# A change to a kernel

A Trainium2 kernel in Tile for eight cores. Each change is traced through the code before it is run; then its result is given, and at the end why.

## The inputs

From the reference program:

~~~python
kernel_name = 'mk_seq_preln_d2_jaxref_r8_e9e58f'
~~~

The reference program's inputs, by name, type and shape, before any split over the cores:

~~~text
L0_attn_x: bfloat16 [16, 256, 128]
L0_attn_Wq: bfloat16 [128, 128]
L0_attn_bq: bfloat16 [128]
L0_attn_Wk: bfloat16 [128, 128]
L0_attn_bk: bfloat16 [128]
L0_attn_Wv: bfloat16 [128, 128]
L0_attn_bv: bfloat16 [128]
L0_attn_Wg: bfloat16 [128, 128]
L0_attn_bg: bfloat16 [128]
L0_attn_Wo: bfloat16 [128, 128]
L0_attn_bo: bfloat16 [128]
L0_attn_gamma: bfloat16 [128]
L0_attn_beta: bfloat16 [128]
L0_ffn_gate_w: bfloat16 [128, 64]
L0_ffn_gate_b: bfloat16 [64]
L0_ffn_w1: bfloat16 [64, 128, 512]
L0_ffn_b1: bfloat16 [64, 512]
L0_ffn_w2: bfloat16 [64, 512, 128]
L0_ffn_b2: bfloat16 [64, 128]
L1_attn_W_kv_down: bfloat16 [128, 128]
L1_attn_W_k_up: bfloat16 [128, 128]
L1_attn_W_v_up: bfloat16 [128, 128]
L1_attn_W_q: bfloat16 [128, 128]
L1_attn_W_q_rope: bfloat16 [128, 32]
L1_attn_W_k_rope: bfloat16 [128, 32]
L1_attn_W_o: bfloat16 [128, 128]
L1_ffn_Wr: bfloat16 [8, 128]
L1_ffn_W1: bfloat16 [8, 512, 128]
L1_ffn_W2: bfloat16 [8, 128, 256]
~~~

## The kernel

This version passes the check below. Parts that the changes do not touch are left out, as marked.

~~~python
import numpy as np
import ml_dtypes
import concourse.tile as tile
import concourse.bass as bass
from concourse import mybir
BF = mybir.dt.bfloat16
H = mybir.dt.float16
I32 = mybir.dt.int32
F = mybir.dt.float32
U32 = mybir.dt.uint32
ACT = mybir.ActivationFunctionType
ALU = mybir.AluOpType
# ... lines 13 to 26 left out
def _tables():
# ... lines 28 to 33 left out
    parts["M1"] = np.where(p[None, :] > p[:, None], -1e30, 0.0)
    parts["M2"] = np.where(p[:, None] > p[None, :], -1e30, 0.0)
# ... lines 36 to 38 left out
    for h in SMALL:
        if h == 0:
            gm.append((s == t).astype(np.float64))
        else:
            gm.append(((s // (2 * h) == t // (2 * h)) & (s % (2 * h) < h) & (t % (2 * h) >= h)).astype(np.float64))
# ... lines 44 to 54 left out
    parts["iota"] = np.broadcast_to(np.arange(64.0), (128, 64))
# ... lines 56 to 63 left out
    for k, v in parts.items():
        order[k] = (off, v.shape[1])
        off += v.shape[1]
        arrs.append(v)
# ... lines 68 to 70 left out
    fp["base"] = np.broadcast_to(512.0 * (eg // 8) + 256.0 * (eg % 2) + (eg % 8) // 2 - 3.0, (128, 64))
    r = p % 64
    hm = np.zeros((128, 4))
    for hh in range(4):
        hm[:, hh] = np.where(r < 32, (r // 8 == hh), 1.0)
    fp["hm"] = hm
# ... lines 77 to 87 left out
    for k, v in fp.items():
        forder[k] = (off, v.shape[1])
        off += v.shape[1]
        farrs.append(v)
    ft = np.concatenate(farrs, axis=1).astype(np.float32)
    sel = (np.arange(8)[None, :] < np.arange(8)[:, None]).astype(np.float32)
    hb = np.repeat(hm[:, :, None], 256, axis=2).reshape(128, 1024).astype(np.float16)
    hneg = -hb
    return bt, order, ft, forder, sel, hb, hneg
def kernel(tc, ins, outs):
    nc = tc.nc
    V, S, G, T, D = nc.vector, nc.scalar, nc.gpsimd, nc.tensor, nc.sync
# ... lines 100 to 105 left out
    with tc.sbuf_pool(name="sb", bufs=1) as sb, \
         tc.sbuf_pool(name="wk", bufs=2) as wk, \
         tc.psum_pool(name="pa", bufs=8) as pa, \
         tc.tile_pool(name="dr", bufs=1, space=bass.MemoryType.DRAM) as dr:
        def b1(name, dt=F, n=512):
            return pa.tile([128, n], dt, name=name, tag="b1")
        def mm(out, lhsT, rhs, start=True, stop=True, **kw):
            return T.matmul(out, lhsT=lhsT, rhs=rhs, start=start, stop=stop, skip_group_check=True, **kw)
# ... lines 114 to 124 left out
        def load_col(k, eng=D):
            t = sb.tile([128, 1], BF, name="c_" + k)
            eng.dma_start(out=t[:], in_=ins[k][:].unsqueeze(1))
            return t
        def load_row(k, eng=D):
            n = ins[k].shape[-1]
            t = sb.tile([1, n], BF, name="r_" + k)
            eng.dma_start(out=t[:], in_=ins[k][:].unsqueeze(0))
# ... lines 133 to 174 left out
        Wo1 = load_w("L1_attn_W_o")
# ... lines 176 to 183 left out
        HB = sb.tile([128, 4, 256], H, name="HB")
        D.dma_start(out=HB[:].rearrange("p h k -> p (h k)"), in_=hb_d[:, :])
        KMG = [sb.tile([128, 2, 2, 4, 256], H, name=f"KMG{b}") for b in range(2)]
        for b in range(2):
            for i in range(2):
                for xy in range(2):
                    o_ = slice(64 - 64 * i, 128 - 64 * i)
                    D.dma_start(out=KMG[b][o_, i, xy].rearrange("p h k -> p (h k)"), in_=hn_d[o_, :])
# ... lines 192 to 196 left out
        def warm(func, src):
            S.activation(wsink[:], src, func)
        warm(ACT.Sigmoid, mhalf[0:1, 0:1])
        identH = sb.tile([128, 128], H, name="identH")
        identF = sb.tile([128, 128], F, name="identF")
        def stats(src, name, tiles=(0, 1, 2, 3), off=0):
            nt = len(tiles)
            st = wk.tile([128, nt, 6], F, name=name + "_st", tag=f"st{nt}")
            mv = sb.tile([128, nt, 2], F, name=name + "_mv")
            rs = sb.tile([128, nt], F, name=name + "_rs")
            for j, c in enumerate(tiles):
                V.bn_stats(out=st[:, j, :], in_=src[:, c, :])
            for j in range(nt):
                V.bn_aggr(out=mv[:, j, :], in_=st[:, j, :])
            V.tensor_scalar(out=rs[:], in0=mv[:, :, 1], scalar1=1e-5, scalar2=None, op0=ALU.add)
            G.tensor_tensor(out=rs[:], in0=rs[:], in1=mhalf[:, 0:nt], op=ALU.pow)
            return mv, rs
        def norm1(dst, src, mv, rs, j):
            V.tensor_scalar(out=dst, in0=src, scalar1=mv[:, j, 0:1], scalar2=rs[:, j:j + 1], op0=ALU.subtract, op1=ALU.mult)
        def transpose2(dst, src2, name, eng=None):
            p = pa.tile([128, 256], H, name=name + "_p", tag="b1")
            for c in range(2):
                T.transpose(p[:, c * 128:(c + 1) * 128], src2[:, c, :], identH[:])
            (eng or S.copy)(dst, p[:])
        QKL_ = sb.tile([128, 5120], H, name="QKL", tag="big")
        QKL = QKL_[:].rearrange("p (l z t) -> p l z t", l=5, z=2)
        for li in range(3):
            G.memset(QKL[:, li], 0.0)
# ... lines 225 to 229 left out
        mv0, rs0 = stats(xs, "ln0")
        V.tensor_copy(identH[:], ident)
# ... lines 232 to 242 left out
        G.tensor_tensor(out=xnbo[:], in0=xn[:], in1=bo[:].unsqueeze(1).broadcast_to([128, 4, 128]), op=ALU.add)
# ... lines 244 to 253 left out
        V.tensor_scalar(out=QK[:, 1, :], in0=pk[:], scalar1=bk[:], scalar2=None, op0=ALU.add)
        pv = b1("pv")
        mm(pv[:], ones[0:1, :], bv[:].unsqueeze(1).broadcast_to([1, 4, 128]), True, False)
# ... lines 257 to 259 left out
        def halves(ap, h):
            return ap.rearrange("p (n two h) -> p n two h", two=2, h=h)
        psm = [b1(f"psm{z}", n=384) for z in range(2)]
        msk = [sb.tile([128, 3, 128], H, name=f"msk{z}") for z in range(2)]
        def small(h):
            li = SMALL.index(h)
            pv_ = psm[li // 3][:].rearrange("p (l c t) -> p l c t", l=3, c=4)
            for b in range(16):
                i, c = b % 4, b // 4
                sl = slice(32 * b, 32 * b + 32)
                kk = QK[:, 1, sl] if h <= 1 else QKL[:, li - 1, 1, sl]
                qq = QK[:, 0, sl] if h == 0 else QKL[:, li - 1, 0, sl]
                mm(pv_[32 * i:32 * i + 32, li % 3, c, :], kk, qq, tile_position=(0, 32 * i))
        def mask3(z):
            gm = C("gm").rearrange("p (z l t) -> p z l t", z=2, l=3)[:, z].unsqueeze(2).broadcast_to([128, 3, 4, 32])
            V.tensor_tensor(out=msk[z][:].rearrange("p l (c t) -> p l c t", c=4),
                            in0=psm[z][:].rearrange("p (l c t) -> p l c t", l=3, c=4), in1=gm, op=ALU.mult)
# ... lines 277 to 279 left out
        for h in [1, 2, 4, 8, 16, 32, 64, 128]:
# ... lines 281 to 291 left out
            if h < 128:
                nx = RS2 if h == 1 else wk.tile([128, 2, 512], F, name=f"RS{2 * h}", tag="RS", bufs=3)
                nR, nS = halves(nx[:, 0, :], h), halves(nx[:, 1, :], h)
                V.tensor_tensor(out=nR[:, :, 1, :], in0=R_[:, :, 1, :], in1=R_[:, :, 0, h - 1:h].broadcast_to([128, nb, h]), op=ALU.mult)
                S.copy(nR[:, :, 0, :], R_[:, :, 0, :])
                if h == 1:
                    S.copy(nS[:, :, 0, :], R_[:, :, 1, :])
                else:
                    V.tensor_tensor(out=nS[:, :, 0, :], in0=S_[:, :, 0, :], in1=R_[:, :, 1, h - 1:h].broadcast_to([128, nb, h]), op=ALU.mult)
                    S.copy(nS[:, :, 1, :], S_[:, :, 1, :])
            if h > 1:
                G.tensor_tensor(out=halves(Kd, h)[:, :, 0, :], in0=k_[:, :, 0, :], in1=S_[:, :, 0, :], op=ALU.mult)
            qe = G if h in (4, 16, 64) else V
            qe.tensor_tensor(out=halves(Qd, h)[:, :, 1, :], in0=q_[:, :, 1, :], in1=R_[:, :, 1, :], op=ALU.mult)
            if h == 1:
                S.copy(vsb[:].rearrange("p c d -> p (c d)"), pv[:])
            if h <= 16:
                small(h)
            if h == 4:
                mask3(0)
                ba = sb.tile([128, 128], H, name="ba")
                V.tensor_tensor(out=ba[:], in0=msk[0][:, 0, :], in1=msk[0][:, 1, :], op=ALU.add)
                V.tensor_tensor(out=ba[:], in0=ba[:], in1=msk[0][:, 2, :], op=ALU.add)
# ... lines 315 to 318 left out
        V.tensor_tensor(out=bb[:], in0=msk[1][:, 0, :], in1=msk[1][:, 1, :], op=ALU.add)
        V.tensor_tensor(out=ba[:], in0=ba[:], in1=msk[1][:, 2, :], op=ALU.add)
        bav, bbv = (t[:].rearrange("p (c t) -> p c t", c=4) for t in (ba, bb))
        for i in range(4):
            r_ = slice(32 * i, 32 * i + 32)
            V.tensor_tensor(out=ATd[r_, :, r_], in0=bav[r_], in1=bbv[r_], op=ALU.add)
# ... lines 325 to 333 left out
        S.mul(ATd[0:32, :, 32:64], pbv[0:32, :, 32:64], 0.125)
        S.mul(ATd[64:96, :, 96:128], pbv[64:96, :, 96:128], 0.125)
        S.mul(ATd[0:64, :, 64:128], pbv[0:64, :, 64:128], 0.125)
# ... lines 337 to 340 left out
        S.mul(ATx[:].rearrange("p a b -> p (a b)"), px[:, 0:256], 0.125)
# ... lines 342 to 345 left out
        for a in range(2):
            po = b1(f"po{a}", n=256)
            for c in (2 * a, 2 * a + 1):
                cs = slice((c % 2) * 128, (c % 2) * 128 + 128)
# ... lines 350 to 352 left out
            hs = slice(256 * a, 256 * a + 256)
            S.mul(oT[:, hs], po[:], 0.125)
# ... lines 355 to 357 left out
            V.scalar_tensor_tensor(out=y[:, 2 * a:2 * a + 2].rearrange("p c d -> p (c d)"), in0=py[:], scalar=64.0,
                                   in1=xnbo[:, 2 * a:2 * a + 2].rearrange("p c d -> p (c d)"), op0=ALU.mult, op1=ALU.add)
        ln1 = []
        for a in range(2):
            tl = (2 * a, 2 * a + 1)
            mv, rs = stats(y, f"ln1{a}", tl)
            ln1.append(rs)
            for j, c in enumerate(tl):
                V.scalar_tensor_tensor(out=yt[:, c, :], in0=y[:, c, :], scalar=mv[:, j, 0:1], in1=gam[:], op0=ALU.subtract, op1=ALU.mult)
# ... lines 367 to 372 left out
        G.tensor_tensor(out=xpb[:], in0=xs[:], in1=bet[:].unsqueeze(1).broadcast_to([128, 4, 128]), op=ALU.add)
        plgs = []
        for a in range(2):
            plg = b1(f"plg{a}", n=128)
            mm(plg[:], ones[0:1, :], gb[:].unsqueeze(1).broadcast_to([1, 2, 64]), True, False)
            plgs.append(plg)
        for a in range(2):
            tl = (2 * a, 2 * a + 1)
            for j, c in enumerate(tl):
                V.scalar_tensor_tensor(out=x1[:, c, :], in0=yt[:, c, :], scalar=ln1[a][:, j:j + 1], in1=xpb[:, c, :], op0=ALU.mult, op1=ALU.add)
            mv, rs = stats(x1, f"ln2{a}", tl)
            for j, c in enumerate(tl):
                norm1(x2b[:, c, :], x1[:, c, :], mv, rs, j)
            transpose2(x2T[:, 256 * a:256 * a + 256], x2b[:, 2 * a:2 * a + 2, :], f"x2T{a}")
            plg = plgs[a]
            for j, c in enumerate(tl):
                mm(plg[:, j * 64:(j + 1) * 64], x2T[:, c * 128:(c + 1) * 128], gw[:], False, j == 1)
            for j, c in enumerate(tl):
                V.max(out=mx[:, c, :], in_=plg[:, j * 64:(j + 1) * 64])
            V.tensor_tensor(out=Mk[:, :, 2 * a:2 * a + 2, :].rearrange("p s c e -> p c s e"), in0=plg[:].rearrange("p (c s e) -> p c s e", c=2, e=8),
                            in1=mx[:, 2 * a:2 * a + 2, 2:3].unsqueeze(2).broadcast_to([128, 2, 8, 8]), op=ALU.is_ge)
            S.copy(lg[:, 2 * a:2 * a + 2, :].rearrange("p c e -> p (c e)"), plg[:])
# ... lines 395 to 401 left out
        pt = pa.tile([128, 512], BF, name="pt", tag="b1")
        T.transpose(pt[:, 0:128], Wd[:], ident)
        T.transpose(pt[:, 128:136], Wr[:], ident[0:8, 0:8])
        WdT = sb.tile([128, 136], BF, name="WdT")
        S.copy(WdT[:], pt[:, 0:136])
# ... lines 407 to 411 left out
        S.copy(WKV[:], pc[:, 0:288])
        ptw = pa.tile([128, 1024], BF, name="ptw", tag="b1")
        for c in range(4):
            T.transpose(ptw[:, c * 128:(c + 1) * 128], w1f[:, c, :], ident)
        for c in range(2):
            T.transpose(ptw[:, 512 + c * 128:512 + (c + 1) * 128], w2f[:, c * 128:(c + 1) * 128], ident)
        WTm = sb.tile([128, 768], BF, name="WTm")
        S.copy(WTm[:], ptw[:, 0:768])
        WE = sb.tile([128, 8, 768], BF, name="WE")
# ... lines 421 to 423 left out
        with tc.collective(replica_groups=GROUPS, shared_outs=[xall[:], Mall[:], call[:], WE[:]], sems=4) as cc:
# ... lines 425 to 429 left out
            i3 = cc.remote_dma_broadcast_einops(WE[:], WTm[:], remote_sem=s3, repeat="R p f -> S p R f")
# ... lines 431 to 433 left out
            cc.wait_inc(s3, i3, acquire=[WE[:]])
# ... lines 435 to 437 left out
        for z in range(2):
# ... lines 439 to 443 left out
            S.copy(Wb[:, 4 * z:4 * z + 4], pwv[0:32])
# ... lines 445 to 448 left out
        V.tensor_tensor(out=SE[:, 1, :], in0=pp[0:32, :], in1=tot[:], op=ALU.add)
        Pb = sb.tile([32, 8], BF, name="Pb")
        V.tensor_scalar(out=Pb[:], in0=SE[:, 0, :], scalar1=100.0, scalar2=None, op0=ALU.min)
        AB = sb.tile([32, 2, 8, 64], BF, name="AB", tag="s2d")
        iota32 = C("iota", 32).unsqueeze(1).broadcast_to([32, 8, 64])
        for z in range(2):
            V.tensor_tensor(out=AB[:, z], in0=iota32, in1=SE[:, z].unsqueeze(2).broadcast_to([32, 8, 64]), op=ALU.is_ge)
        och = sb.tile([32, 8, 64], BF, name="och")
        V.tensor_tensor(out=och[:], in0=AB[:, 0], in1=AB[:, 1], op=ALU.subtract)
        pG = b1("pG")
        for e in range(8):
            mm(pG[:, 64 * e:64 * e + 64], Wb[:, e, :], och[:, e, :], True, False)
            mm(pG[:, 64 * e:64 * e + 64], Pb[:, e:e + 1].broadcast_to([32, 128]), och[:, e, :], False, True)
        Lt = sb.tile([128, 8, 64], BF, name="Lt")
        V.tensor_tensor(out=Lt[:], in0=pG[:].rearrange("p (e s) -> p e s", e=8),
                        in1=C("iota").unsqueeze(1).broadcast_to([128, 8, 64]), op=ALU.is_le)
# ... lines 465 to 475 left out
        V.tensor_scalar(out=tix[:], in0=pr[:], scalar1=4095.0, scalar2=None, op0=ALU.min)
        xg = sb.tile([128, 4, 128], H, name="xg")
        xrows = xall[:].rearrange("r p c d -> (r p c) d")
        for j in range(4):
            G.indirect_dma_start(out=xg[:, j, :], out_offset=None, in_=xrows,
# ... lines 481 to 485 left out
        mm(pcu[:], selh[:].broadcast_to([8, 128]), call[:].unsqueeze(1).broadcast_to([8, 4, 64]), True, False)
# ... lines 487 to 493 left out
        V.tensor_tensor(out=dl[:], in0=mx3[:, 0:3], in1=mx3[:, 0:1].broadcast_to([128, 3, 4]), op=ALU.subtract)
# ... lines 495 to 500 left out
        for q in range(4):
            ph = b1(f"ph{q}")
            mm(ph[:], eb1[:], ident[0:32, 8 * q:8 * q + 8].unsqueeze(2).broadcast_to([32, 8, 64]), True, False)
            phs.append(ph)
        def second(j):
            js = slice(128 * j, 128 * j + 128)
# ... lines 507 to 512 left out
            V.tensor_copy(ysb[:, js], pyy[:])
        with tc.manual_schedule(engines={mybir.EngineType.PE}):
            for j in range(4):
                js = slice(128 * j, 128 * j + 128)
                pxj = pa.tile([128, 128], H, name="pxj", tag="b1")
                T.transpose(pxj[:], xg[:, j, :], identH[:])
                V.tensor_copy(xbT[:, js], pxj[:])
                if j >= 2:
                    second(j - 2)
                for jj in range(8):
                    e, hc = 2 * j + jj // 4, jj % 4
                    mm(phs[j][:, 64 * jj:64 * jj + 64], ew1[:, e, hc * 128:(hc + 1) * 128], xbT[:, 64 * e:64 * e + 64], False, jj == 7)
                S.activation(hT[:, 8 * j:8 * j + 8, :].rearrange("p a b -> p (a b)"), phs[j][:], ACT.Gelu)
            second(2)
            second(3)
        yall = dr.tile([8, 128, 4, 128], H, name="yall")
        yv = yall[:].rearrange("r p c d -> p r (c d)")
        with tc.collective(replica_groups=GROUPS, shared_outs=[yall[:]], sems=1) as cc:
            (s0,) = cc.sems
            inc = 0
            for z in range(2):
                zs = slice(256 * z, 256 * z + 256)
                inc += cc.remote_dma_broadcast_einops(yv[:, :, zs], ysb[:, zs], remote_sem=s0, repeat="R p f -> S p R f")
            cc.wait_inc(s0, inc, acquire=[yall[:]])
        warm(ACT.Exp, ysb[0:1, 511:512])
        vld = sb.tile([128, 4, 64], F, name="vld")
        V.tensor_scalar(out=vld[:].rearrange("p c e -> p (c e)"), in0=pcu[:], scalar1=64.5, scalar2=None, op0=ALU.is_le)
        slot = sb.tile([128, 4, 64], F, name="slot")
        V.tensor_scalar(out=slot[:].rearrange("p c e -> p (c e)"), in0=pcu[:], scalar1=4.0, scalar2=None, op0=ALU.mult)
        V.tensor_tensor(out=slot[:], in0=slot[:], in1=CF("base").unsqueeze(1).broadcast_to([128, 4, 64]), op=ALU.add)
        V.tensor_tensor(out=slot[:], in0=slot[:], in1=vld[:], op=ALU.mult)
        oh = sb.tile([128, 3, 4, 64], F, name="oh")
        for k in range(3):
            V.tensor_tensor(out=oh[:, k], in0=lg[:], in1=mx[:, :, k:k + 1].broadcast_to([128, 4, 64]), op=ALU.is_equal)
            V.tensor_tensor(out=oh[:, k], in0=oh[:, k], in1=slot[:], op=ALU.mult)
        rix = sb.tile([128, 3, 4], F, name="rix")
        V.tensor_reduce(out=rix[:], in_=oh[:], op=ALU.add, axis=AX.X)
        gv = sb.tile([128, 3, 4], F, name="gv")
        V.tensor_scalar(out=gv[:], in0=rix[:], scalar1=0.5, scalar2=None, op0=ALU.is_ge)
        rixu = sb.tile([128, 3, 4], U32, name="rixu")
        V.tensor_scalar(out=rixu[:], in0=rix[:], scalar1=-1.0, scalar2=0.0, op0=ALU.add, op1=ALU.max)
        om = sb.tile([128, 3, 4], F, name="om")
        V.tensor_scalar(out=om[:], in0=sg[:], scalar1=-1.0, scalar2=1.0, op0=ALU.mult, op1=ALU.add)
        V.reciprocal(out=om[:], in_=om[:])
        V.tensor_tensor(out=sg[:], in0=sg[:], in1=om[:], op=ALU.mult)
        sm = sb.tile([128, 4], F, name="sm")
        V.tensor_reduce(out=sm[:], in_=sg[:].rearrange("p k c -> p c k"), op=ALU.add, axis=AX.X)
        V.reciprocal(out=sm[:], in_=sm[:])
        V.tensor_tensor(out=gv[:], in0=gv[:], in1=sg[:], op=ALU.mult)
        V.tensor_tensor(out=gv[:], in0=gv[:], in1=sm[:].unsqueeze(1).broadcast_to([128, 3, 4]), op=ALU.mult)
        WP = sb.tile([128, 6, 128], H, name="WP")
        V.memset(WP[:, 4:6, :], 0.0)
        def wp(lo, hi):
            return WP[:, lo:hi, :].rearrange("p x (i s) -> p x i s", i=2)
        for lo, wm, wr in ((0, Wq1[:], Wqr[:]), (2, WKV[:, 0:128], WKV[:, 256:288])):
            S.copy(wp(lo, lo + 2)[:, :, :, 0:32], wm.rearrange("p (x i s) -> p x i s", x=2, i=2))
            S.copy(wp(lo, lo + 2)[:, :, :, 32:64], wr.unsqueeze(1).unsqueeze(1).broadcast_to([128, 2, 2, 32]))
            z = 4 + lo // 2
            S.copy(wp(z, z + 1)[:, 0, :, 48:64], wr[:, 0:16].unsqueeze(1).broadcast_to([128, 2, 16]))
            S.mul(wp(z, z + 1)[:, 0, :, 32:48], wr[:, 16:32].unsqueeze(1).broadcast_to([128, 2, 16]), -1.0)
        V.tensor_copy(identF[:], ident)
        yrows = yall[:].rearrange("r p c d -> (r p c) d")
        x2 = sb.tile([128, 4, 128], F, name="x2", tag="s2a")
        ygs = {}
        def fetch(c):
            ygs[c] = sb.tile([128, 3, 128], H, name=f"yg{c}")
            for k in range(3):
                G.indirect_dma_start(out=ygs[c][:, k, :], out_offset=None, in_=yrows,
                                     in_offset=bass.IndirectOffsetOnAxis(ap=rixu[:, k, c:c + 1], axis=0))
        def combine(c):
            for k in range(3):
                V.scalar_tensor_tensor(out=x2[:, c, :], in0=ygs[c][:, k, :], scalar=gv[:, k, c:c + 1],
                                       in1=(x1 if k == 0 else x2)[:, c, :], op0=ALU.mult, op1=ALU.add)
        NB = 2
        SC = float(1.0 / np.sqrt(40.0))
        x3 = sb.tile([128, 4, 128], F, name="x3", tag="s2b")
        okm = sb.tile([128, 2, 2, 16], BF, name="okm")
        QG = [sb.tile([128, 2, 2, 256], H, name=f"QG{b}") for b in range(NB)]
        KX = [sb.tile([128, 2, 256], H, name=f"KX{b}") for b in range(NB)]
        va = [sb.tile([128, 2, 16, 9], H, name=f"va{b}") for b in range(NB)]
# ... lines 593 to 666 stand in the diff
        def scores(b, items):
            for kt, xy, i in items:
                nq = 2 - kt
                n = 4 // nq
                w = wtile(kt, xy, i)
                for z in range(nq):
                    ps_ = b1("st")
                    o = ps_[:].rearrange("p (h q) -> p h q", h=n)
                    mm(o[:, :, 0:128], ident, C("M2").unsqueeze(1).broadcast_to([128, n, 128]), True, False)
                    for g in range(n):
                        mm(o[:, g, :], KMG[b][:, i, xy, n * z + g, kt * 128:kt * 128 + 128], QG[b][:, i, xy, kt * 128:256], False, True)
                    S.activation(w[:, n * z:n * z + n, :], o, ACT.Exp, scale=SC)
                WT[b][kt, xy, i] = w
        def attend_max(b):
            NEG = wk.tile([128, 2, 128], BF, name="NEG", tag="NEG")
            NMT = wk.tile([128, 2, 128], BF, name="NMT", tag="NMT")
            V.memset(NEG[:], 0.0)
            for qt in range(2):
                for xy, i in GRP:
                    rows = slice(64 * i, 64 * i + 64)
                    co = 64 * i + 4 * xy
                    for kt in range(qt + 1):
                        ps_ = b1("sc")
                        o = ps_[:].rearrange("p (h k) -> p h k", h=4)
                        diag = kt == qt
                        mm(o, QG[b][rows, i, xy, qt * 128:qt * 128 + 128], KMG[b][rows, i, xy, :, kt * 128:kt * 128 + 128], True, not diag,
                           tile_position=(64 * i, 0))
                        if diag:
                            mm(o, ident, C("M1").unsqueeze(1).broadcast_to([128, 4, 128]), False, True)
                        n4 = wk.tile([128, 4], F, name=f"n4{kt}", tag=f"n4{kt}")
                        V.tensor_reduce(out=n4[:], in_=o, op=ALU.max, axis=AX.X, negate=True)
                        if kt == 0:
                            first = n4
                    if qt == 0:
                        V.tensor_copy(NEG[:, qt, co:co + 4], n4[:])
                    else:
                        V.tensor_tensor(out=NEG[:, qt, co:co + 4], in0=n4[:], in1=first[:], op=ALU.min)
                pn = pa.tile([128, 128], BF, name="pn", tag="b1")
                T.transpose(pn[:], NEG[:, qt, :], ident)
                V.tensor_copy(NMT[:, qt, :], pn[:])
            Wt = {}
            for kt in range(2):
                for xy, i in GRP:
                    rows = slice(64 * i, 64 * i + 64)
                    tp = (64 * i, 0)
                    nq = 2 - kt
                    w = wtile(kt, xy, i)
                    for qi in range(nq):
                        qt = kt + qi
                        ps_ = b1("st")
                        o = ps_[:].rearrange("p (h q) -> p h q", h=4)
                        diag = qt == kt
                        if diag:
                            mm(o, ident, C("M2").unsqueeze(1).broadcast_to([128, 4, 128]), True, False)
                        for hh in range(4):
                            col = 64 * i + 4 * xy + hh
                            mm(o[:, hh, :], KMG[b][rows, i, xy, hh, kt * 128:kt * 128 + 128], QG[b][rows, i, xy, qt * 128:qt * 128 + 128],
                               (not diag) and hh == 0, False, tile_position=tp)
# ... lines 725 to 735 stand in the diff
            xt = sb.tile([128, 256], H, name=f"x4T{b}{tag}")
            transpose2(xt[:], xh, f"x4T{b}{tag}")
# ... lines 738 to 743 stand in the diff
            for j in range(2):
# ... lines 745 to 758 stand in the diff
            for j in range(2):
# ... lines 760 to 810 stand in the diff
            okf = sb.tile([1, 1], F, name=f"okf{b}")
            V.tensor_reduce(out=okf[:], in_=pok[0:1, :], op=ALU.add, axis=AX.X)
            oki = sb.tile([1, 1], I32, name=f"oki{b}")
            V.tensor_copy(oki[:], okf[:])
            return oki
        def fallback(b, oki):
# ... lines 817 to 823 stand in the diff
            oall = ob[:, 2048 * b:2048 * b + 2048].rearrange("p (r f) -> p r f", r=8)
            with tc.collective(replica_groups=GROUPS, shared_outs=[oall], sems=1) as cc:
                (s0,) = cc.sems
# ... lines 827 to 857 stand in the diff
~~~

## The check

Each version is built for the chip and then run in the instruction-level simulator with its race detector on. The run must end, and the outputs must be finite and agree with the reference within bounds. A version can fail by a data race, a semaphore race, a deadlock, NaN or inf, wrong values, a read of memory that it has not written, or a refusal by the build. The simulator fills memory that was never written with NaN and refuses most reads of bytes that still belong to an earlier tile. Tile gives a tile its slot at its first write; tiles of one tag take their slots in the order in which the code first writes them, while other ready work may be reordered; a deadlock over slots is found when the kernel is built.

## Change 1, to the kernel above

~~~diff
--- before.py
+++ after.py
@@ -593,74 +593,86 @@
         for b in range(NB):
             V.memset(va[b][:, :, :, 8:9], 1.0)
         hm = CF("hm")
-        def project(b):
-            tl = (2 * b, 2 * b + 1)
-            mv, rs = stats(x2, f"ln3{b}", tl)
+        lnx = {}
+        def proj_stats(b):
+            lnx[b] = stats(x2, f"ln3{b}", (2 * b, 2 * b + 1))
+        prj = {}
+        def proj_pe(b):
+            mv, rs = lnx[b]
             xh = sb.tile([128, 2, 128], H, name=f"x3h{b}")
             for j in range(2):
                 norm1(xh[:, j, :], x2[:, 2 * b + j, :], mv, rs, j)
             xt = sb.tile([128, 256], H, name=f"x3T{b}")
             transpose2(xt[:], xh, f"x3T{b}")
-            p1 = [b1("p1k"), b1("p1q")]
-            for w in (2, 3, 0, 1):
-                mm(p1[0 if w >= 2 else 1][:, (w % 2) * 256:(w % 2 + 1) * 256], WP[:, w, :], xt[:])
-            p2 = b1("p2")
+            pk_, p2, pq_ = b1("p1k"), b1("p2"), b1("p1q")
+            for w in range(2):
+                mm(pk_[:, w * 256:(w + 1) * 256], WP[:, 2 + w, :], xt[:])
             for w in range(2):
                 mm(p2[:, w * 256:(w + 1) * 256], WP[:, 4 + w, :], xt[:])
+            for w in range(2):
+                mm(pq_[:, w * 256:(w + 1) * 256], WP[:, w, :], xt[:])
             pv1 = b1("pv1", n=256)
             for qt in range(2):
                 mm(pv1[:, qt * 128:(qt + 1) * 128], xt[:, qt * 128:(qt + 1) * 128], WKV[:, 128:256])
+            S.copy(va[b][:, :, :, 0:8], pv1[:].rearrange("p (c h d) -> p c h d", c=2, d=8))
+            prj[b] = (pk_, p2, pq_)
+        def proj_rot(b):
+            pk_, p2, pq_ = prj[b]
             t1 = sb.tile([128, 4, 256], H, name=f"t1{b}")
             r2 = sb.tile([128, 2, 256], H, name=f"r2{b}")
             cosb = CF("cos").unsqueeze(1).broadcast_to([128, 2, 256])
-            V.tensor_tensor(out=t1[:, 2:4], in0=p1[0][:].rearrange("p (w t) -> p w t", w=2), in1=cosb, op=ALU.mult)
+            V.tensor_tensor(out=t1[:, 2:4], in0=pk_[:].rearrange("p (w t) -> p w t", w=2), in1=cosb, op=ALU.mult)
             V.tensor_tensor(out=r2[:], in0=p2[:].rearrange("p (w t) -> p w t", w=2),
                             in1=CF("sin").unsqueeze(1).broadcast_to([128, 2, 256]), op=ALU.mult)
             V.tensor_tensor(out=KX[b][:], in0=t1[:, 2:4], in1=r2[:, 1:2].broadcast_to([128, 2, 256]), op=ALU.add)
-            V.tensor_tensor(out=t1[:, 0:2], in0=p1[1][:].rearrange("p (w t) -> p w t", w=2), in1=cosb, op=ALU.mult)
+            hi = slice(64, 128)
             if b == 0:
                 for hh in range(4):
-                    S.mul(KMG[b][64:128, 1, :, hh, :], KX[b][64:128], hm[64:128, hh:hh + 1])
+                    S.mul(KMG[b][hi, 1, :, hh, :], KX[b][hi], hm[hi, hh:hh + 1])
             else:
-                for xy in range(2):
-                    G.tensor_tensor(out=KMG[b][64:128, 1, xy], in0=KX[b][64:128, xy].unsqueeze(1).broadcast_to([64, 4, 256]), in1=HB[64:128], op=ALU.mult)
-            for i in range(2):
-                rw = slice(64 * i, 64 * i + 64)
-                V.tensor_tensor(out=QG[b][rw, i], in0=t1[rw, 0:2], in1=r2[rw, 0:1].broadcast_to([64, 2, 256]), op=ALU.add)
-            for xy in range(2):
-                V.tensor_tensor(out=KMG[b][0:64, 0, xy], in0=KX[b][0:64, xy].unsqueeze(1).broadcast_to([64, 4, 256]), in1=HB[0:64], op=ALU.mult)
-            for i in range(2):
+                G.tensor_tensor(out=KMG[b][hi, 1, 0], in0=KX[b][hi, 0].unsqueeze(1).broadcast_to([64, 4, 256]), in1=HB[hi], op=ALU.mult)
+                for hh in range(4):
+                    S.mul(KMG[b][hi, 1, 1, hh, :], KX[b][hi, 1], hm[hi, hh:hh + 1])
+            V.tensor_tensor(out=t1[:, 0:2], in0=pq_[:].rearrange("p (w t) -> p w t", w=2), in1=cosb, op=ALU.mult)
+            def qrow(i):
                 rw = slice(64 * i, 64 * i + 64)
                 ot = slice(64 - 64 * i, 128 - 64 * i)
+                V.tensor_tensor(out=QG[b][rw, i], in0=t1[rw, 0:2], in1=r2[rw, 0:1].broadcast_to([64, 2, 256]), op=ALU.add)
                 V.tensor_tensor(out=QG[b][ot, i], in0=QG[b][rw, i], in1=KX[b][rw], op=ALU.mult)
-            S.copy(va[b][:, :, :, 0:8], pv1[:].rearrange("p (c h d) -> p c h d", c=2, d=8))
+            def kmask(xy):
+                V.tensor_tensor(out=KMG[b][0:64, 0, xy], in0=KX[b][0:64, xy].unsqueeze(1).broadcast_to([64, 4, 256]), in1=HB[0:64], op=ALU.mult)
+            qrow(0)
+            kmask(0)
+            kmask(1)
+            qrow(1)
         GRP = [(xy, i) for i in range(2) for xy in range(2)]
-        def mix(b, Wt, check):
-            for qt in range(2):
-                c = 2 * b + qt
-                pav = b1("pav", n=144)
-                pv_ = pav[:].rearrange("p (h d) -> p h d", d=9)
-                for xy, i in GRP:
-                    for hh in range(4):
-                        h = 8 * xy + 4 * i + hh
-                        for kt in range(qt + 1):
-                            qo = (qt - kt) * 128
-                            mm(pv_[:, h, :], Wt[kt, xy, i][:, hh, qo:qo + 128], va[b][:, kt, h, :], kt == 0, kt == qt)
-                rc = wk.tile([128, 16], F, name="rc", tag="rc")
-                V.reciprocal(out=rc[:], in_=pv_[:, :, 8])
-                at = wk.tile([128, 16, 8], H, name="at", tag="at")
-                V.tensor_tensor(out=at[:], in0=pv_[:, :, 0:8], in1=rc[:].unsqueeze(2).broadcast_to([128, 16, 8]), op=ALU.mult)
-                if check:
-                    ok1 = wk.tile([128, 16], F, name="ok1", tag="ok1")
-                    V.tensor_scalar(out=ok1[:], in0=rc[:], scalar1=1e30, scalar2=None, op0=ALU.is_le)
-                    V.scalar_tensor_tensor(out=okm[:, b, qt], in0=pv_[:, :, 8], scalar=1e30, in1=ok1[:], op0=ALU.is_le, op1=ALU.mult)
-                pat = pa.tile([128, 128], H, name="pat", tag="b1")
-                T.transpose(pat[:], at[:].rearrange("p h d -> p (h d)"), identH[:])
-                atT = wk.tile([128, 128], H, name="atT", tag="atT")
-                S.copy(atT[:], pat[:])
-                pz = b1("pz", n=128)
-                mm(pz[:], atT[:], Wo1[:])
-                V.tensor_tensor(out=x3[:, c, :], in0=pz[:], in1=x2[:, c, :], op=ALU.add)
+        def mix_av(b, qt, Wt, check):
+            pav = b1("pav", n=144)
+            pv_ = pav[:].rearrange("p (h d) -> p h d", d=9)
+            for xy, i in GRP:
+                for hh in range(4):
+                    h = 8 * xy + 4 * i + hh
+                    for kt in range(qt + 1):
+                        qo = (qt - kt) * 128
+                        mm(pv_[:, h, :], Wt[kt, xy, i][:, hh, qo:qo + 128], va[b][:, kt, h, :], kt == 0, kt == qt)
+            rc = wk.tile([128, 16], F, name="rc", tag="rc")
+            V.reciprocal(out=rc[:], in_=pv_[:, :, 8])
+            at = wk.tile([128, 16, 8], H, name="at", tag="at")
+            V.tensor_tensor(out=at[:], in0=pv_[:, :, 0:8], in1=rc[:].unsqueeze(2).broadcast_to([128, 16, 8]), op=ALU.mult)
+            if check:
+                ok1 = wk.tile([128, 16], F, name="ok1", tag="ok1")
+                V.tensor_scalar(out=ok1[:], in0=rc[:], scalar1=1e30, scalar2=None, op0=ALU.is_le)
+                V.scalar_tensor_tensor(out=okm[:, b, qt], in0=pv_[:, :, 8], scalar=1e30, in1=ok1[:], op0=ALU.is_le, op1=ALU.mult)
+            return at
+        def mix_out(b, qt, at):
+            c = 2 * b + qt
+            pat = pa.tile([128, 128], H, name="pat", tag="b1")
+            T.transpose(pat[:], at[:].rearrange("p h d -> p (h d)"), identH[:])
+            atT = wk.tile([128, 128], H, name="atT", tag="atT")
+            S.copy(atT[:], pat[:])
+            pz = b1("pz", n=128)
+            mm(pz[:], atT[:], Wo1[:])
+            V.tensor_tensor(out=x3[:, c, :], in0=pz[:], in1=x2[:, c, :], op=ALU.add)
         def wtile(kt, xy, i):
             return wk.tile([128, 4, (2 - kt) * 128], BF, name=f"w{kt}{xy}{i}", tag=f"w{kt}{xy}{i}")
         WT = [{}, {}]
@@ -725,11 +737,13 @@
                             mm(o[:, hh, :], ident[rows, col:col + 1].broadcast_to([64, 128]), NMT[rows, qt, :], False, hh == 3, tile_position=tp)
                         S.activation(w[:, :, qi * 128:qi * 128 + 128], o, ACT.Exp, scale=SC)
                     Wt[kt, xy, i] = w
-            mix(b, Wt, False)
+            for qt in range(2):
+                mix_out(b, qt, mix_av(b, qt, Wt, False))
         xo = sb.tile([128, 4, 128], BF, name="xo")
-        def ffn_head(b, tag, tanh):
-            tl = (2 * b, 2 * b + 1)
-            mv, rs = stats(x3, f"ln4{b}{tag}", tl)
+        def ffn_norm(b, tag):
+            return stats(x3, f"ln4{b}{tag}", (2 * b, 2 * b + 1))
+        def ffn_in(b, tag, ms):
+            mv, rs = ms
             xh = sb.tile([128, 2, 128], H, name=f"x4h{b}{tag}")
             for j in range(2):
                 norm1(xh[:, j, :], x3[:, 2 * b + j, :], mv, rs, j)
@@ -738,6 +752,8 @@
             pl = b1("pl", n=16)
             for j in range(2):
                 mm(pl[:, j * 8:(j + 1) * 8], xt[:, j * 128:(j + 1) * 128], WdT[:, 128:136])
+            return xt, pl
+        def ffn_route(xt, pl):
             l4 = wk.tile([128, 2, 8], F, name="l4", tag="l4")
             V.tensor_copy(l4[:].rearrange("p c e -> p (c e)"), pl[:])
             m4 = wk.tile([128, 2, 8], F, name="m4", tag="m4")
@@ -745,14 +761,14 @@
                 V.max(out=m4[:, j, :], in_=l4[:, j, :])
             mid = wk.tile([128, 2, 1], F, name="mid", tag="mid")
             V.tensor_tensor(out=mid[:], in0=m4[:, :, 0:1], in1=m4[:, :, 1:2], op=ALU.add)
+            k4 = wk.tile([128, 2, 8], F, name="k4", tag="k4")
+            V.tensor_tensor(out=k4[:], in0=l4[:], in1=m4[:, :, 1:2].broadcast_to([128, 2, 8]), op=ALU.is_ge)
             d4 = wk.tile([128, 2, 8], F, name="d4", tag="d4")
             for j in range(2):
                 V.scalar_tensor_tensor(out=d4[:, j, :], in0=mid[:, j, :].broadcast_to([128, 8]), scalar=-0.5, in1=l4[:, j, :], op0=ALU.mult, op1=ALU.add)
             e4 = wk.tile([128, 2, 8], F, name="e4", tag="e4")
             S.activation(e4[:], d4[:], ACT.Tanh)
-            k4 = wk.tile([128, 2, 8], F, name="k4", tag="k4")
-            V.tensor_tensor(out=k4[:], in0=l4[:], in1=m4[:, :, 1:2].broadcast_to([128, 2, 8]), op=ALU.is_ge)
-            V.tensor_scalar(out=k4[:], in0=k4[:], scalar1=0.25 if tanh else 0.5, scalar2=None, op0=ALU.mult)
+            V.tensor_scalar(out=k4[:], in0=k4[:], scalar1=0.5, scalar2=None, op0=ALU.mult)
             g4 = wk.tile([128, 2, 8], H, name="g4", tag="g4")
             V.scalar_tensor_tensor(out=g4[:], in0=e4[:], scalar=1.0, in1=k4[:], op0=ALU.add, op1=ALU.mult)
             pg4 = pa.tile([128, 256], H, name="pg4", tag="b1")
@@ -760,51 +776,57 @@
                 T.transpose(pg4[0:8, j * 128:(j + 1) * 128], g4[:, j, :], identH[:])
             gT = wk.tile([8, 256], H, name="gT", tag="gT")
             V.tensor_copy(gT[:], pg4[0:8, :])
-            xws = []
-            for e2 in range(4):
-                pw4 = b1("pw4")
-                xw = wk.tile([128, 2, 256], H, name="xw", tag=f"xw{e2}", bufs=2)
-                for z in range(2):
-                    e = 2 * e2 + z
-                    mm(pw4[:, 256 * z:256 * z + 256], identH[0:8, e:e + 1].broadcast_to([8, 128]), gT[:])
-                xb2 = xt[:].unsqueeze(1).broadcast_to([128, 2, 256])
-                if e2 < 2:
-                    V.tensor_tensor(out=xw[:], in0=xb2, in1=pw4[:].rearrange("p (z t) -> p z t", z=2), op=ALU.mult)
-                else:
-                    gB = wk.tile([128, 2, 256], H, name="gB", tag="gB")
-                    S.copy(gB[:].rearrange("p z t -> p (z t)"), pw4[:])
-                    G.tensor_tensor(out=xw[:], in0=xb2, in1=gB[:], op=ALU.mult)
-                xws.append(xw)
-            return xt, xws, tanh
-        def ffn_body(b, xt, xws, tanh):
+            return gT
+        def ffn_gate(xt, gT, e2):
+            pw4 = b1("pw4")
+            xw = wk.tile([128, 2, 256], H, name="xw", tag=f"xw{e2}", bufs=2)
+            for z in range(2):
+                e = 2 * e2 + z
+                mm(pw4[:, 256 * z:256 * z + 256], identH[0:8, e:e + 1].broadcast_to([8, 128]), gT[:])
+            V.tensor_tensor(out=xw[:], in0=xt[:].unsqueeze(1).broadcast_to([128, 2, 256]), in1=pw4[:].rearrange("p (z t) -> p z t", z=2), op=ALU.mult)
+            return xw
+        def ffn_acc(b):
             po4 = b1("po4", n=256)
             mm(po4[:], C("zero", 1), ones[0:1, :].unsqueeze(1).broadcast_to([1, 2, 128]), True, False)
             for j in range(2):
                 sel = identF[:].rearrange("p (m two) -> p two m", two=2)[:, j, :]
                 for t in range(2):
                     mm(po4[64 * t:64 * t + 64, j * 128:(j + 1) * 128], sel, x3[:, 2 * b + t, :], False, False, tile_position=(0, 64 * t))
+            return po4
+        def ffn_up(e, xt, xws, tanh):
+            pgt = b1("pgt")
+            pvl = b1("pvl")
+            for f in range(2):
+                mm(pgt[:, f * 256:(f + 1) * 256], WE[:, e, 256 + f * 128:256 + (f + 1) * 128], xt[:])
+            for f in range(2):
+                mm(pvl[:, f * 256:(f + 1) * 256], WE[:, e, f * 128:(f + 1) * 128], xws[e // 2][:, e % 2, :])
+            sl = wk.tile([128, 512], H, name="sl", tag="sl")
+            ac = wk.tile([128, 2, 256], H, name=f"ac{e}", tag=f"ac{e % 2}")
+            acf = ac[:].rearrange("p f t -> p (f t)")
+            if tanh:
+                th = wk.tile([128, 512], H, name="th", tag="th")
+                S.activation(th[:], pgt[:], ACT.Tanh, scale=0.5)
+                V.scalar_tensor_tensor(out=sl[:], in0=th[:], scalar=1.0, in1=pgt[:], op0=ALU.add, op1=ALU.mult)
+                V.scalar_tensor_tensor(out=acf, in0=sl[:], scalar=0.5, in1=pvl[:], op0=ALU.mult, op1=ALU.mult)
+            else:
+                S.activation(sl[:], pgt[:], ACT.Silu)
+                V.tensor_tensor(out=acf, in0=pvl[:], in1=sl[:], op=ALU.mult)
+            return ac
+        def ffn_down(e, ac, po4):
+            acv = ac[:].rearrange("p f (m two) -> p f two m", two=2)
+            for j in range(2):
+                for f in range(2):
+                    mm(po4[:, j * 128:(j + 1) * 128], acv[:, f, j, :], WE[:, e, 512 + f * 128:512 + (f + 1) * 128], False, e == 7 and f == 1)
+        def ffn_end(b, po4):
+            S.copy(xo[:, 2 * b:2 * b + 2, :].rearrange("p c d -> p (c d)"), po4[:])
+        def ffn_all(b, tag):
+            xt, pl = ffn_in(b, tag, ffn_norm(b, tag))
+            gT = ffn_route(xt, pl)
+            xws = [ffn_gate(xt, gT, e2) for e2 in range(4)]
+            po4 = ffn_acc(b)
             for e in range(8):
-                pgt = b1("pgt")
-                pvl = b1("pvl")
-                for f in range(2):
-                    mm(pgt[:, f * 256:(f + 1) * 256], WE[:, e, 256 + f * 128:256 + (f + 1) * 128], xt[:])
-                for f in range(2):
-                    mm(pvl[:, f * 256:(f + 1) * 256], WE[:, e, f * 128:(f + 1) * 128], xws[e // 2][:, e % 2, :])
-                sl = wk.tile([128, 512], H, name="sl", tag="sl")
-                if tanh:
-                    th = wk.tile([128, 512], H, name="th", tag="th")
-                    S.activation(th[:], pgt[:], ACT.Tanh, scale=0.5)
-                    V.scalar_tensor_tensor(out=sl[:], in0=th[:], scalar=1.0, in1=pgt[:], op0=ALU.add, op1=ALU.mult)
-                else:
-                    S.activation(sl[:], pgt[:], ACT.Silu)
-                ac = wk.tile([128, 2, 256], H, name=f"ac{e}", tag=f"ac{e % 2}")
-                V.tensor_tensor(out=ac[:].rearrange("p f t -> p (f t)"), in0=pvl[:], in1=sl[:], op=ALU.mult)
-                acv = ac[:].rearrange("p f (m two) -> p f two m", two=2)
-                for j in range(2):
-                    for f in range(2):
-                        mm(po4[:, j * 128:(j + 1) * 128], acv[:, f, j, :], WE[:, e, 512 + f * 128:512 + (f + 1) * 128],
-                           False, e == 7 and f == 1)
-            S.copy(xo[:, 2 * b:2 * b + 2, :].rearrange("p c d -> p (c d)"), po4[:])
+                ffn_down(e, ffn_up(e, xt, xws, True), po4)
+            ffn_end(b, po4)
         def flag(b):
             pok = b1("pok", n=32)
             mm(pok[0:1, :], ones[:, 0:1], okm[:, b].rearrange("p q h -> p (q h)"))
@@ -817,7 +839,7 @@
             rv = nc.values_load(oki[0:1, 0:1], min_val=0, max_val=4096)
             with tc.If(rv < 4096):
                 attend_max(b)
-                ffn_body(b, *ffn_head(b, "m", b == 0))
+                ffn_all(b, "m")
         out2 = outs[0][:, :, :].flatten_outer_dims().rearrange("(r b p c) d -> b p r (c d)", r=8, b=2, c=2)
         ob = sb.tile([128, 5120], BF, name="oall", tag="big")
         def emit(b):
@@ -827,31 +849,83 @@
                 i0 = cc.remote_dma_broadcast_einops(oall, xo[:, 2 * b:2 * b + 2, :].rearrange("p c d -> p (c d)"), remote_sem=s0, repeat="R p f -> S p R f")
                 cc.wait_inc(s0, i0, acquire=[oall])
             D.dma_start(out=out2[b], in_=oall)
-        ALLG = [(kt, xy, i) for kt in range(2) for xy, i in GRP]
-        with tc.manual_schedule(engines={mybir.EngineType.PE, mybir.EngineType.Pool}):
+        I0 = [(0, 0, 0), (0, 1, 0)]
+        I1 = [(0, 0, 1), (0, 1, 1)]
+        K1 = [(1, xy, i) for xy, i in GRP]
+        ET = mybir.EngineType
+        with tc.manual_schedule(engines={ET.PE, ET.Pool, ET.DVE, ET.Activation}):
             fetch(0)
             fetch(1)
             combine(0)
             combine(1)
             fetch(2)
-            project(0)
+            proj_stats(0)
             fetch(3)
+            proj_pe(0)
             combine(2)
+            proj_rot(0)
+            scores(0, I0)
             combine(3)
-            scores(0, ALLG[:2])
-            project(1)
-        scores(0, ALLG[2:])
-        mix(0, WT[0], True)
-        f0 = flag(0)
-        scores(1, ALLG)
-        h0 = ffn_head(0, "", True)
-        mix(1, WT[1], True)
-        f1 = flag(1)
-        ffn_body(0, *h0)
-        h1 = ffn_head(1, "", False)
-        warm(ACT.Silu, WT[1][ALLG[-1]][0:1, 3, 127:128])
-        fallback(0, f0)
-        emit(0)
-        ffn_body(1, *h1)
-        fallback(1, f1)
-        emit(1)
+            proj_stats(1)
+            proj_pe(1)
+            scores(0, I1)
+            proj_rot(1)
+            scores(0, K1)
+            a00 = mix_av(0, 0, WT[0], True)
+            a01 = mix_av(0, 1, WT[0], True)
+            mix_out(0, 0, a00)
+            scores(1, I0[:1])
+            mix_out(0, 1, a01)
+            f0 = flag(0)
+            m0 = ffn_norm(0, "")
+            scores(1, I0[1:])
+            scores(1, I1[:1])
+            xt0, pl0 = ffn_in(0, "", m0)
+            scores(1, I1[1:])
+            g0 = ffn_route(xt0, pl0)
+            scores(1, K1[:2])
+            xw0 = [ffn_gate(xt0, g0, e2) for e2 in range(2)]
+            scores(1, K1[2:])
+            po0 = ffn_acc(0)
+            up = {}
+            up[0] = ffn_up(0, xt0, xw0, True)
+            xw0 += [ffn_gate(xt0, g0, e2) for e2 in range(2, 4)]
+            a10 = mix_av(1, 0, WT[1], True)
+            a11 = mix_av(1, 1, WT[1], True)
+            up[1] = ffn_up(1, xt0, xw0, False)
+            mix_out(1, 0, a10)
+            ffn_down(0, up[0], po0)
+            mix_out(1, 1, a11)
+            up[2] = ffn_up(2, xt0, xw0, False)
+            ffn_down(1, up[1], po0)
+            f1 = flag(1)
+            m1 = ffn_norm(1, "")
+            up[3] = ffn_up(3, xt0, xw0, False)
+            ffn_down(2, up[2], po0)
+            xt1, pl1 = ffn_in(1, "", m1)
+            up[4] = ffn_up(4, xt0, xw0, False)
+            ffn_down(3, up[3], po0)
+            g1 = ffn_route(xt1, pl1)
+            up[5] = ffn_up(5, xt0, xw0, False)
+            ffn_down(4, up[4], po0)
+            xw1 = [ffn_gate(xt1, g1, e2) for e2 in range(2)]
+            up[6] = ffn_up(6, xt0, xw0, False)
+            ffn_down(5, up[5], po0)
+            xw1 += [ffn_gate(xt1, g1, e2) for e2 in range(2, 4)]
+            up[7] = ffn_up(7, xt0, xw0, False)
+            ffn_down(6, up[6], po0)
+            ffn_down(7, up[7], po0)
+            ffn_end(0, po0)
+            fallback(0, f0)
+            emit(0)
+            po1 = ffn_acc(1)
+            prev = None
+            for e in range(8):
+                ac = ffn_up(e, xt1, xw1, False)
+                if prev is not None:
+                    ffn_down(e - 1, prev, po1)
+                prev = ac
+            ffn_down(7, prev, po1)
+            ffn_end(1, po1)
+            fallback(1, f1)
+            emit(1)
~~~

### Trace

1. Hunks, in order.
 - `project` becomes `proj_stats`, `proj_pe` and `proj_rot`. They touch PSUM tag `b1` tiles `p1k`, `p2`, `p1q`, `pv1`, and SBUF tiles `KX`, `KMG`, `QG`, `va`. For b=1 half of a mask moves from Pool to ScalarE.
 - `mix` becomes `mix_av` and `mix_out`, so `at` now lives between two calls.
 - `attend_max` calls the two halves in turn.
 - `ffn_head` becomes `ffn_norm`, `ffn_in`, `ffn_route` and `ffn_gate`. The factor 0.25/0.5 becomes 0.5, and the `gB` copy goes.
 - `ffn_body` becomes `ffn_acc`, `ffn_up`, `ffn_down` and `ffn_end`. The tanh form gains a factor 0.5.
 - The driver now sits in one manual schedule over PE, Pool, DVE and Activation, and holds `fallback` and `emit` too.

2. Arithmetic of the gate. Before, with tanh, the 0.25 in `k4` carried one half for the routing tanh and one for silu. Now `scalar1=0.5` carries the routing half alone. The tanh form computes `(th+1)*pgt`, then `0.5*sl*pvl`. Since silu(x) = 0.5·x·(1+tanh(x/2)) and `scale=0.5`, both forms agree. Expert 0 of b=0 uses tanh and experts 1 to 7 use Silu against the same `xw0`, which is consistent because the scale no longer depends on the form. `ffn_all` uses tanh for every expert, also consistent.

3. Operand legality. `in0=th, in1=pgt` and `in0=sl, in1=pvl` have one PSUM input each. The Trainium skill's PSUM page allows VectorE at most one PSUM tensor input, so these are legal. `ffn_gate` reads `xt` from SBUF and `pw4` from PSUM: one again. The Pool multiplication reads `KX` and `HB`, both SBUF.

4. Does each part of `KMG` get its values? For b=1, Pool writes `[hi, 1, 0]` with shape [64,4,256]. ScalarE writes `[hi, 1, 1, hh, :]`, [64,256], for hh = 0..3, scaled by `hm[hi, hh:hh+1]`. `HB` is loaded from `hb`, which repeats `hm` along 256, so the values match. Rows 0:64 of i=0 come from `kmask(0)` and `kmask(1)`; the opposite halves were loaded from `hn_d`. All four blocks are covered.

5. `QG`: `qrow(0)` writes rows 0:64 of i=0 from `t1`+`r2`, then rows 64:128 from `QG[b][rw, i]` times `KX[b][rw]`. `t1[:, 0:2]` is written just before the first `qrow`. `qrow(1)` mirrors this. The inputs of each product start in one quadrant. `scores(0, I0)` reads only i=0, after `qrow(0)` and both `kmask` calls in the code.

6. Could the split leave a name unread or unwritten? `lnx[b]` is set by `proj_stats(0)` before `proj_pe(0)`. `proj_stats(0)` follows `combine(1)`, and `proj_stats(1)` follows `combine(3)`, so columns 2 and 3 of `x2` are written. `prj[1]` is set before `proj_rot(1)`, which precedes `scores(1, I0[:1])`. `WT[0]` holds all eight entries after I0, I1 and K1, before `mix_av(0, 0, ...)`. `WT[1]` is complete after `K1[2:]`, before `a10`.

7. PSUM slots, 8 of one bank. A build cycle would need more than eight tiles whose last reader lies later in the fixed order.
 - In `proj_pe(0)`: transpose tile, `p1k`, `p2`, `p1q`, `pv1`, at most five; two are read within the call.
 - After `proj_pe(1)` three remain, and `scores(0, I1)` takes one `st` at a time, released by its Exp.
 - `pl0` spans one score item: two live.
 - From `ffn_acc(0)` on, `po0` stays, plus short-lived tiles such as `pgt` and `pvl`, or one `pw4`, or one `pav`, `pat`, `pz` or `pok`. Around `ffn_in(1)` to `ffn_route`: `po0`, `pl1`, `pgt`, `pvl`, four.
 - `po1` starts after `emit(0)`.
 The count stays below eight. Program order itself satisfies every data edge, so fixing four queues to it does not create a loop by itself.

8. Is a long-lived `po0` a problem when slots rotate? Between `ffn_acc(0)` and `ffn_end(0)` well over eight `b1` tiles pass. The former `ffn_body` likewise held `po4` across sixteen tiles, and slots are drawn from a free pool, so only the live count matters: four.

9. SBUF tags with two buffers.
 - `at`: `a00`, `a01` live together, two; `a10` is first written after `mix_out(0, 1, a01)`.
 - `ac0`: `up[0]` is read by `ffn_down(0,...)` before `up[2]`; `ac1` likewise.
 - `xw0..xw3`: the tiles of `xw0` and `xw1` need at most two buffers in each tag. The third in `fallback(0)` comes after `up[7]`, the last reader of `xw0`.
 - `gT`: `g0`'s last gate precedes `g1`.
 - The `w…` tags hold WT[0] and WT[1]; both are read before the fallback's third.
 `gB` is removed, so space shrinks.

10. Accumulation. In `po0`, the zero matmul starts the bank over 128 partitions and 256 columns, and everything after uses start False, including the last `ffn_down(7)`. Interleaved starts are in other tiles, hence other banks. Column halves in `p1k`, `p2`, `pw4` each start afresh, but nothing accumulates there, so the bit clearing of a `first_mm` is harmless.

11. Fallback order. `fallback(0, f0)` follows `ffn_end(0, po0)`, so a repaired `xo` overwrites the ordinary one before `emit(0)`. `f0` reads `okm[:, 0]` after `a00` and `a01` wrote both halves. `ffn_acc(0)` reads `x3` columns 0 and 1 after both `mix_out` calls. The same order holds for b=1.

12. The `tc.If` and the collective now lie inside the manual schedule. `oki` is written long before, and everything the body needs precedes it in code. Nothing printed makes such nesting illegal, and of the collective the Trainium skill does not say; this remains the unproved place. The dropped `warm` only preloaded a table: the ScalarE page has a load placed before each activation that needs one.

13. Weighing: no race, unwritten read, scale error or slot cycle follows. The riskiest access is the triple use of the `xw` tags with `fallback(0)`, closed by `up[7] = ffn_up(7, xt0, xw0, False)` preceding it. Residual risk is the branch and collective inside the manual block. The forecast is a pass.

Verdict before the run: it passes the check (chance of passing: 80 in 100).

### Result

The version passed the check.

## Why change 1 passed

A near version deadlocked:

~~~text
concourse.bass_interp.DeadlockException: Deadlock detected!
Tile sc_1572 (needed by I-1568, BassTileConditionalBlock from kernel.py::840) is waiting for a slot of tag 'b1' of pool 'pa' (bufs=8); only 1 of that tag's slots is held (by po4_1543), but this control-flow block can't start until as many are free as its body uses.
If the tiles on a line above must be live at the same time, raise bufs= for their tag or give some of them another tag.
Core 0, ins I-2047, InstRemoteDMABroadcastHostgenTriggerAnt from kernel.py::847 deadlocked waiting for instruction I-1568, BassTileConditionalBlock from kernel.py::840 to start in instruction I-2047
[cut]
~~~

From that version to this one:

~~~diff
--- before.py
+++ after.py
@@ -915,9 +915,9 @@
             up[7] = ffn_up(7, xt0, xw0, False)
             ffn_down(6, up[6], po0)
-            po1 = ffn_acc(1)
             ffn_down(7, up[7], po0)
             ffn_end(0, po0)
             fallback(0, f0)
             emit(0)
+            po1 = ffn_acc(1)
             prev = None
             for e in range(8):
~~~

The place that could most easily have broken is the point where `fallback(0, f0)` meets PSUM tag `b1` of pool `pa`, `bufs=8`. The deciding rule comes from the message: a control-flow block "can't start until as many are free as its body uses". With 1 of 8 slots held the block could not start, so its body is counted as using all eight. Every `b1` tile must therefore be released before the block.

In the passing version `ffn_end(0, po0)`, the last reader of `po0`, stands before `fallback(0, f0)`, and `po1 = ffn_acc(1)` stands after `emit(0)`. No `b1` tile is live across the block. `ffn_end(1, po1)` does the same before `fallback(1, f1)`.

The near version called `ffn_acc(1)` before `ffn_down(7, up[7], po0)`. Its tile, named `po4` in `ffn_acc`, is the holder `po4_1543`: `po0` is finished before the fallback, the readers of `po1` come after it, and moving this one line is the whole difference between the deadlock and the pass. Block I-1568 waited for that slot, the slot waited for matmuls and `ffn_end(1, po1)` placed later in the same manual order, and the broadcast I-2047 in `emit` waited for the block.

The live `xw1` tiles do no harm: each `xw{e2}` tag has two buffers and the body writes one.

On a chip. No chip run of this version is shown, and a pass in the simulator leaves that open.

The trace in hindsight. The forecast was right, but its reasons miss the rule that decides. Step 7 records "`po1` starts after `emit(0)`" without seeing that this line carries the pass.

Step 7 is false in "A build cycle would need more than eight tiles whose last reader lies later": the near version deadlocked with 1 tile held. Step 8 is false in "only the live count matters: four": at the control-flow block of `fallback(0, f0)` all eight `b1` slots must be free.

Step 13 is false in naming the "triple use of the `xw` tags" as the riskiest access; the `b1` slot at the block is.

The result settles step 12's doubt: the branch and the collective may stand inside the manual schedule.

To carry over. When a change hoists a PSUM allocation or moves it near a `tc.If` in a manual schedule, check for each tag that no tile live across the block and not used in its body leaves fewer free slots than its body uses, not merely that the live count is within `bufs`.
